# Group-norm statistics rescheduled: the sum pass runs one image earlier, and one two-column matmul reduces one image's squares together with the next image's sum

A Trainium2 kernel in raw Bass, reviewed for correctness before it was run.

## The reference

~~~python
import numpy as np
import jax
import jax.numpy as jnp
def _softmax(x, axis=-1):
    return jax.nn.softmax(x, axis=axis)
def _gelu(x):
    return jax.nn.gelu(x, approximate=True)
def _silu(x):
    return jax.nn.silu(x)
def _sigmoid(x):
    return jax.nn.sigmoid(x)
def _layernorm(x, axis=-1, eps=1e-05):
    m = jnp.mean(x, axis=axis, keepdims=True)
    v = jnp.var(x, axis=axis, keepdims=True)
    return (x - m) / jnp.sqrt(v + eps)
def _scatter_add(tgt, idx, src, axis=0):
    return tgt.at[idx].add(src)
def _segment_sum(src, seg, n):
    return jax.ops.segment_sum(src, seg, n)
kernel_name = 'mk_conv_preact_d1_conv_nchw256_r2_d849b3'
def setup_inputs(seed: int=0):
    np.random.seed(seed)
    _w = jnp.asarray
    def _rec_inputs():
        import jax
        import jax.numpy as jnp
        _gk = jax.random.key(seed)
        x = -0.0002091 + 1 * jax.random.normal(jax.random.fold_in(_gk, 1), (32, 128, 56, 56), jnp.float32)
        return x
    x = _rec_inputs()
    def _L0_conv_setup():
        import jax, jax.numpy as jnp
        import numpy as np
        THRESHOLD = 0.05
        def _quantize(weight, Wp, Wn):
            max_val = jnp.max(jnp.abs(weight))
            safe_max = jnp.where(max_val > 0, max_val, jnp.ones_like(max_val))
            w_norm = jnp.where(max_val > 0, weight / safe_max, weight)
            delta = THRESHOLD * jnp.max(jnp.abs(w_norm))
            tern = jnp.where(w_norm > delta, 1.0, jnp.where(w_norm < -delta, -1.0, 0.0)).astype(weight.dtype)
            wq = jnp.where(tern > 0, Wp[0] * tern, jnp.where(tern < 0, Wn[0] * tern, tern))
            return wq
        key = jax.random.key(seed)
        k1, k2, k3 = jax.random.split(key, 3)
        x = jax.random.normal(k1, (32, 128, 56, 56), dtype=jnp.float32)
        weight = jax.random.normal(k2, (128, 128, 3, 3), dtype=jnp.float32) * 0.05
        bias = jax.random.normal(k3, (128,), dtype=jnp.float32) * 0.01
        Wp = jnp.ones((1,), dtype=jnp.float32)
        Wn = jnp.ones((1,), dtype=jnp.float32)
        return {'x': x, 'weight': weight, 'bias': bias, 'Wp': Wp, 'Wn': Wn}
    _L0_conv_all = _L0_conv_setup()
    _L0_conv_in = {k: v for k, v in _L0_conv_all.items() if k in ('weight', 'bias', 'Wp', 'Wn')}
    del _L0_conv_all
    return {'x': x, 'L0_conv_weight': _L0_conv_in['weight'], 'L0_conv_bias': _L0_conv_in['bias'], 'L0_conv_Wp': _L0_conv_in['Wp'], 'L0_conv_Wn': _L0_conv_in['Wn']}
def reference(x, L0_conv_weight, L0_conv_bias, L0_conv_Wp, L0_conv_Wn):
    import jax
    import jax.numpy as jnp
    def _L0_conv_ref(x, weight, bias, Wp, Wn):
        import jax, jax.numpy as jnp
        import numpy as np
        THRESHOLD = 0.05
        def _quantize(weight, Wp, Wn):
            max_val = jnp.max(jnp.abs(weight))
            safe_max = jnp.where(max_val > 0, max_val, jnp.ones_like(max_val))
            w_norm = jnp.where(max_val > 0, weight / safe_max, weight)
            delta = THRESHOLD * jnp.max(jnp.abs(w_norm))
            tern = jnp.where(w_norm > delta, 1.0, jnp.where(w_norm < -delta, -1.0, 0.0)).astype(weight.dtype)
            wq = jnp.where(tern > 0, Wp[0] * tern, jnp.where(tern < 0, Wn[0] * tern, tern))
            return wq
        wq = _quantize(weight, Wp, Wn)
        out = jax.lax.conv_general_dilated(x, wq, window_strides=(1, 1), padding=((1, 1), (1, 1)), lhs_dilation=(1, 1), rhs_dilation=(1, 1), dimension_numbers=('NCHW', 'OIHW', 'NCHW'), feature_group_count=1)
        return out + bias[None, :, None, None]
    def _gn(v, G=32, eps=1e-05):
        B_, C_, H_, W_ = v.shape
        g = v.reshape(B_, G, C_ // G, H_, W_)
        m = jnp.mean(g, axis=(2, 3, 4), keepdims=True)
        s = jnp.var(g, axis=(2, 3, 4), keepdims=True)
        return ((g - m) / jnp.sqrt(s + eps)).reshape(v.shape)
    def _ln_c(v, eps=1e-06):
        m = jnp.mean(v, axis=1, keepdims=True)
        s = jnp.var(v, axis=1, keepdims=True)
        return (v - m) / jnp.sqrt(s + eps)
    def _ln_t(v, eps=1e-05):
        m = jnp.mean(v, axis=-1, keepdims=True)
        s = jnp.var(v, axis=-1, keepdims=True)
        return (v - m) / jnp.sqrt(s + eps)
    def _to_tokens(v):
        B_, C_, H_, W_ = v.shape
        return v.reshape(B_, C_, H_ * W_).transpose(0, 2, 1)
    def _from_tokens(t, like):
        B_, C_, H_, W_ = like.shape
        return t.transpose(0, 2, 1).reshape(B_, C_, H_, W_)
    x = x + _L0_conv_ref(_gn(x), L0_conv_weight, L0_conv_bias, L0_conv_Wp, L0_conv_Wn)
    return x
_drawn_inputs = setup_inputs
def setup_inputs(seed=0):
    import zlib
    import numpy as np
    out = dict(_drawn_inputs(seed))
    spreads = {}
    factors = {'L0_conv_bias': 174.019}
    for name, (base, spread) in spreads.items():
        noise = np.random.default_rng([zlib.crc32(name.encode()), seed]).standard_normal(out[name].shape)
        drawn = base * np.exp(spread * noise) if base else spread * noise
        out[name] = jnp.asarray(drawn.astype(out[name].dtype))
    for name, factor in factors.items():
        out[name] = (out[name] * factor).astype(out[name].dtype)
    return out
~~~

## The kernel before

This version passed the check below.

~~~python
from contextlib import ExitStack
import concourse.bass as bass
from concourse import mybir
P = 128
GROUPS = 32
EPS = 1e-5
THRESHOLD = 0.05
NORM_SCALE = 256.0
X_BUFS = 4
HALVES = 2
C, D, A, B = range(4)
EVEN, ODD = range(2)
HI, LO = range(2)
PSUM_BANK = 512
ALU = mybir.AluOpType
ACT = mybir.ActivationFunctionType
F16 = mybir.dt.float16
F32 = mybir.dt.float32
I32 = mybir.dt.int32
AX_X = mybir.AxisListType.X
def conv_preact_kernel(nc, x, weight, bias, wp, wn, out):
    N_IMG, CH, H, W = x.shape
    TAPS = 3
    PAIRS = H // 2
    ROWS = PAIRS // HALVES
    COLS = ROWS * W
    ROWS0 = PSUM_BANK // W
    PW = W + 2
    GROUP_N = CH // GROUPS * H * W
    assert CH == P and weight.shape == (P, P, TAPS, TAPS) and PAIRS % HALVES == 0
    assert N_IMG % X_BUFS == 0 and N_IMG >= 2 * X_BUFS
    assert ROWS0 < ROWS and (ROWS - ROWS0) * W < PSUM_BANK - 2
    x_dram = x.rearrange("n c h w -> n c (h w)")
    out_dram = out.rearrange("n c h w -> n c (h w)")
    with ExitStack() as ctx:
        def sb(name, shape, dt=F32):
            return ctx.enter_context(nc.sbuf_tensor(name, shape, dt))
        def sem(name):
            return ctx.enter_context(nc.semaphore(name))
        x_sb = [sb(f"x{b}", [P, H, W]) for b in range(X_BUFS)]
        plane = [[sb(f"plane{b}_{j}", [P, PAIRS, W]) for j in range(4)] for b in range(2)]
        parts = sb("parts", [P, 2, 4, 2, PAIRS, PW], F16)
        c_sb = sb("c_sb", [P, HALVES, ROWS, W])
        d_sb = sb("d_sb", [P, HALVES, ROWS, W])
        y_sb = [sb(f"y{b}", [P, H, W]) for b in range(2)]
        junk = sb("junk", [P, H * W], F16)
        w_raw = y_sb[1][:].rearrange("p h w -> p (h w)")[:, 0:P * TAPS * TAPS]
        w_pos = sb("w_pos", [P, P, TAPS, TAPS], F16)
        w_neg = sb("w_neg", [P, P, TAPS, TAPS], F16)
        w_sum = sb("w_sum", [P, TAPS, P], F16)
        w_mid = sb("w_mid", [P, TAPS, P], F16)
        w_comb = sb("w_comb", [P, 4, TAPS, P], F16)
        w_lhsT = sb("w_lhsT", [P, 4, TAPS, P], F16)
        ident = sb("ident", [P, P], F16)
        group_mean = sb("group_mean", [P, P])
        w_absmax = sb("w_absmax", [P, 1])
        w_max = sb("w_max", [P, 1])
        w_consts = sb("w_consts", [P, 8])
        bias_sb = sb("bias_sb", [P, 1])
        wp_sb = sb("wp_sb", [P, 1])
        wn_sb = sb("wn_sb", [P, 1])
        equal = sb("equal", [P, 1])
        differ = sb("differ", [1, 1], I32)
        no_bias = sb("no_bias", [P, 1])
        root_of_zero = sb("root_of_zero", [P, 1])
        out_scale = sb("out_scale", [P, 2, 2])
        x_sum = sb("x_sum", [P, X_BUFS])
        x_sumsq = sb("x_sumsq", [P, X_BUFS])
        negmean = sb("negmean", [P, X_BUFS])
        neg2mean = sb("neg2mean", [P, X_BUFS])
        mean = sb("mean", [P, X_BUFS])
        var_eps = sb("var_eps", [P, X_BUFS])
        std = sb("std", [P, X_BUFS])
        rstd0 = sb("rstd0", [P, X_BUFS])
        newton = sb("newton", [P, X_BUFS])
        norm_scale = sb("norm_scale", [P, X_BUFS])
        rows_ps = [[ctx.enter_context(nc.psum_tensor(f"{name}_rows{h}", [P, 2 * PSUM_BANK], F32))
                    for name in ("even", "odd")] for h in range(HALVES)]
        FIRST_COL = PSUM_BANK - ROWS0 * W
        mean_ps = rows_ps[1][ODD][:, 2 * PSUM_BANK - 1:2 * PSUM_BANK]
        var_ps = rows_ps[0][EVEN][:, 2 * PSUM_BANK - 1:2 * PSUM_BANK]
        def product_ps(h, odd, r0=0, r1=ROWS):
            return rows_ps[h][odd][:, FIRST_COL + r0 * W:FIRST_COL + r1 * W].rearrange("p (r w) -> p r w", w=W)
        x_loaded = [sem(f"x_loaded{b}") for b in range(X_BUFS)]
        prev_loaded = [sem(f"prev_loaded{b}") for b in range(X_BUFS)]
        residual_added = [[sem(f"residual_added{b}_{h}") for h in range(HALVES)] for b in range(2)]
        y_stored = [[sem(f"y_stored{b}_{h}") for h in range(HALVES)] for b in range(2)]
        w_loaded = sem("w_loaded")
        scalars_loaded = sem("scalars_loaded")
        consts_step = sem("consts_step")
        consts_ready = sem("consts_ready")
        w_max_local = sem("w_max_local")
        w_max_ready = sem("w_max_ready")
        w_step = sem("w_step")
        flag_ready = sem("flag_ready")
        scale_ready = sem("scale_ready")
        pads_zeroed = sem("pads_zeroed")
        w_comb_ready = sem("w_comb_ready")
        w_turned = sem("w_turned")
        w_ready = sem("w_ready")
        sum_ready = sem("sum_ready")
        mean_summed = sem("mean_summed")
        negmean_ready = sem("negmean_ready")
        sumsq_ready = sem("sumsq_ready")
        var_summed = sem("var_summed")
        var_ready = sem("var_ready")
        std_ready = sem("std_ready")
        rstd_ready = sem("rstd_ready")
        newton_ready = sem("newton_ready")
        scale_of_x_ready = sem("scale_of_x_ready")
        edges_ready = sem("edges_ready")
        plane_ready = [sem(f"plane_ready{j}") for j in range(4)]
        hi_ready = [sem(f"hi_ready{j}") for j in range(4)]
        lo_ready = [sem(f"lo_ready{j}") for j in range(4)]
        product_done = [sem(f"product_done{j}") for j in range(4)]
        c_ready = sem("c_ready")
        d_ready = sem("d_ready")
        even_done = sem("even_done")
        odd_done = sem("odd_done")
        def wait(eng, s, value):
            if not (isinstance(value, int) and value <= 0):
                eng.wait_ge(s, value)
        class Image:
            def __init__(self, q, j):
                self.buf = j % X_BUFS
                self.turn = q + j // X_BUFS
                self.pair = j % 2
                self.q, self.j = q, j
            def count(self, per=1, plus=0):
                return self.q * (per * X_BUFS) + (self.j * per + plus)
            def pair_turns(self, per, plus=0):
                return self.q * (per * X_BUFS // 2) + (self.j // 2 * per + plus)
            def half(self, h, per=1, plus=0):
                return self.count(HALVES * per, h * per + plus)
        def slots(p, eng, emit):
            q0 = p * N_IMG // X_BUFS
            def edge_slot(k):
                emit(*[Image(q0, k + d) if 0 <= k + d < N_IMG else None for d in range(-1, 3)])
            for k in range(-1, 2):
                edge_slot(k)
            with eng.Fori(q0, q0 + N_IMG // X_BUFS - 1) as q:
                for j in range(2, X_BUFS + 2):
                    emit(*[Image(q, j + d) for d in range(-1, 3)])
            for k in range(N_IMG - X_BUFS + 2, N_IMG + 1):
                edge_slot(k)
        def turned_ps(j):
            return rows_ps[j // 2][j % 2][:, 0:TAPS * P]
        def b_slice(img):
            return slice(img.buf, img.buf + 1)
        def part(img, j, which):
            return parts[:, img.pair, j, which, :, 1:W + 1]
        block = ctx.enter_context(nc.Block())
        @block.sync
        def _(sp):
            sp.dma_start(w_raw, weight.rearrange("o i h w -> o (i h w)")).then_inc(w_loaded, 16)
            sp.dma_start(bias_sb[:], bias.rearrange("(c a) -> c a", a=1)).then_inc(scalars_loaded, 16)
            sp.dma_start(wp_sb[:], wp.rearrange("(a b) -> a b", a=1).broadcast_to([P, 1])).then_inc(scalars_loaded, 16)
            sp.dma_start(wn_sb[:], wn.rearrange("(a b) -> a b", a=1).broadcast_to([P, 1])).then_inc(scalars_loaded, 16)
            def run(p):
                def half_of(t, h):
                    return t[:, 2 * ROWS * h:2 * ROWS * (h + 1), :].rearrange("p h w -> p (h w)")
                def in_dram(t, img, h):
                    return t[img.count(plus=-p * N_IMG)][:, h * 2 * COLS:(h + 1) * 2 * COLS]
                def load(img, h):
                    wait(sp, residual_added[img.pair][h], img.pair_turns(16, 16 - 16 * (X_BUFS // 2)))
                    sp.dma_start(half_of(x_sb[img.buf], h), in_dram(x_dram, img, h)).then_inc(x_loaded[img.buf], 16)
                def store(img, h):
                    sp.wait_ge(residual_added[img.pair][h], img.pair_turns(16, 16))
                    sp.dma_start(in_dram(out_dram, img, h), half_of(y_sb[img.pair], h)).then_inc(y_stored[img.pair][h], 16)
                def load_first_output(img):
                    for s in plane_ready + [edges_ready, sumsq_ready]:
                        sp.wait_ge(s, img.count(plus=1))
                    for h in range(HALVES):
                        sp.dma_start(half_of(x_sb[img.buf], h), in_dram(out_dram, img, h)).then_inc(prev_loaded[img.buf], 16)
                def emit(prev, now, nxt, ahead):
                    if nxt and not now:
                        load(nxt, 0)
                        load(nxt, 1)
                    if ahead:
                        load(ahead, 0)
                        load(ahead, 1)
                    if prev:
                        store(prev, 0)
                        store(prev, 1)
                    if p and nxt:
                        load_first_output(nxt)
                slots(p, sp, emit)
                for b in range(2):
                    for h in range(HALVES):
                        sp.wait_ge(y_stored[b][h], (p + 1) * N_IMG // 2 * 16)
            run(0)
            sp.wait_ge(flag_ready, 1)
            with sp.If(sp.value_load(differ[0:1, 0:1], min_val=0, max_val=1) != 0):
                run(1)
        @block.gpsimd
        def _(pool):
            nc.gpsimd.memset(group_mean[:], -1.0 / GROUP_N).then_inc(consts_step, 1)
            nc.gpsimd.memset(ident[:], 0.0).then_inc(consts_step, 1)
            pool.wait_ge(consts_step, 2)
            per = P // GROUPS
            g = group_mean[:].rearrange("p (g c) -> p g c", c=per)
            nc.gpsimd.affine_select(out=g, in_=g, compare_op=ALU.is_ge, fill=0.0, base=0,
                                    pattern=[[-per, GROUPS], [0, per]], channel_multiplier=1).then_inc(consts_step, 1)
            nc.gpsimd.affine_select(out=ident[:], in_=ident[:], compare_op=ALU.not_equal, fill=1.0, base=0,
                                    pattern=[[-1, P]], channel_multiplier=1).then_inc(consts_ready, 1)
            pool.wait_ge(consts_step, 3)
            nc.gpsimd.affine_select(out=g, in_=g, compare_op=ALU.is_ge, fill=0.0, base=per - 1,
                                    pattern=[[per, GROUPS], [0, per]], channel_multiplier=-1).then_inc(consts_ready, 1)
            pool.wait_ge(w_max_local, 1)
            nc.gpsimd.partition_all_reduce(w_max[:], w_absmax[:], P, bass.bass_isa.ReduceOp.max).then_inc(w_max_ready, 1)
            def run(p):
                def difference(img, j):
                    pool.wait_ge(x_loaded[img.buf], img.turn * 32 + 32)
                    wait(pool, lo_ready[j], img.count(plus=-1))
                    xs, u = x_sb[img.buf], plane[img.pair][j]
                    even, odd = xs[:, 0:H:2, :], xs[:, 1:H:2, :]
                    o, a, b = {D: (u[:], odd, even),
                               A: (u[:, 1:, :], odd[:, 0:PAIRS - 1, :], odd[:, 1:, :]),
                               B: (u[:, 0:PAIRS - 1, :], even[:, 0:PAIRS - 1, :], even[:, 1:, :])}[j]
                    nc.gpsimd.tensor_tensor(o, a, b, ALU.subtract).then_inc(plane_ready[j], 1)
                def add_residual(img, h):
                    written = img.half(h, 1, 1)
                    loaded = (img.turn - N_IMG // X_BUFS) * 32 + 32
                    if not isinstance(written, int):
                        written, loaded = pool.to_reg(written), pool.to_reg(loaded)
                    pool.wait_ge(consts_ready, 2)
                    pool.wait_ge(even_done, written)
                    pool.wait_ge(odd_done, written)
                    if p:
                        pool.wait_ge(prev_loaded[img.buf], loaded)
                    y, r = (t[:, 2 * ROWS * h:2 * ROWS * (h + 1), :].rearrange("p h w -> p (h w)")
                            for t in (y_sb[img.pair], x_sb[img.buf]))
                    pool.dma_start(y, r, accum_op=ALU.add).then_inc(residual_added[img.pair][h], 16)
                def emit(prev, now, nxt, ahead):
                    if prev:
                        add_residual(prev, 1)
                    if nxt:
                        difference(nxt, D)
                        difference(nxt, A)
                        difference(nxt, B)
                    if now:
                        add_residual(now, 0)
                slots(p, pool, emit)
            run(0)
            pool.wait_ge(flag_ready, 1)
            with pool.If(pool.value_load(differ[0:1, 0:1], min_val=0, max_val=1) != 0):
                run(1)
        @block.scalar
        def _(act):
            act.wait_ge(pads_zeroed, 1)
            nc.scalar.activation(root_of_zero[:], no_bias[:], ACT.Sqrt)
            def run(p):
                def turned_weights():
                    for j in range(4):
                        wait(act, product_done[j], p * N_IMG * HALVES)
                        act.wait_ge(w_turned, 4 * p + j + 1)
                        nc.scalar.activation(w_lhsT[:, j].rearrange("p k c -> p (k c)"), turned_ps(j),
                                             ACT.Copy).then_inc(w_ready, 1)
                def copy_c(img, h):
                    if p == 0:
                        act.wait_ge(scale_ready, 1)
                        act.wait_ge(scalars_loaded, 48)
                    act.wait_ge(product_done[C], img.half(h, 1, 1))
                    wait(act, odd_done, img.half(h, 1, -1))
                    nc.scalar.activation(c_sb[:, h], product_ps(h, EVEN), ACT.Identity,
                                         bias=(no_bias if p else bias_sb)[:, 0:1],
                                         scale=out_scale[:, p, 0:1]).then_inc(c_ready, 1)
                def make_hi(img, j):
                    act.wait_ge(scale_of_x_ready, img.count(plus=1))
                    act.wait_ge(plane_ready[j], img.count(plus=1))
                    if j in (A, B):
                        act.wait_ge(edges_ready, img.count(plus=1))
                    wait(act, product_done[j], img.count(HALVES, -HALVES))
                    nc.scalar.activation(part(img, j, HI), plane[img.pair][j][:], ACT.Copy,
                                         scale=norm_scale[:, b_slice(img)]).then_inc(hi_ready[j], 1)
                def sum_x(img):
                    act.wait_ge(x_loaded[img.buf], img.turn * 32 + 32)
                    nc.scalar.activation(junk[:], x_sb[img.buf][:].rearrange("p h w -> p (h w)"), ACT.Copy,
                                         accum_out=x_sum[:, b_slice(img)]).then_inc(sum_ready, 1)
                def edges(img):
                    act.wait_ge(mean_summed, img.count(plus=1))
                    b = b_slice(img)
                    nc.scalar.activation(neg2mean[:, b], mean_ps, ACT.Copy, scale=2.0)
                    nc.scalar.activation(mean[:, b], mean_ps, ACT.Copy, scale=-1.0)
                    nc.scalar.activation(negmean[:, b], mean_ps, ACT.Copy).then_inc(negmean_ready, 1)
                    act.wait_ge(negmean_ready, img.count(plus=1))
                    for j in (A, B):
                        wait(act, lo_ready[j], img.count(plus=-1))
                    xs, u = x_sb[img.buf], plane[img.pair]
                    nc.scalar.activation(u[A][:, 0, :], xs[:, 1, :], ACT.Identity, bias=mean[:, b], scale=-1.0)
                    nc.scalar.activation(u[B][:, PAIRS - 1, :], xs[:, H - 2, :], ACT.Identity,
                                         bias=negmean[:, b]).then_inc(edges_ready, 1)
                def sum_squares(img):
                    act.wait_ge(negmean_ready, img.count(plus=1))
                    nc.scalar.activation(junk[:], x_sb[img.buf][:].rearrange("p h w -> p (h w)"), ACT.Square,
                                         bias=negmean[:, b_slice(img)],
                                         accum_out=x_sumsq[:, b_slice(img)]).then_inc(sumsq_ready, 1)
                def root(img):
                    act.wait_ge(var_ready, img.count(plus=1))
                    nc.scalar.activation(std[:, b_slice(img)], var_eps[:, b_slice(img)], ACT.Sqrt).then_inc(std_ready, 1)
                def emit(prev, now, nxt, ahead):
                    if now:
                        make_hi(now, A)
                    if nxt:
                        sum_x(nxt)
                    if now:
                        copy_c(now, 0)
                        make_hi(now, B)
                    if nxt:
                        edges(nxt)
                        sum_squares(nxt)
                    if now:
                        copy_c(now, 1)
                    if nxt:
                        root(nxt)
                    if nxt and not now:
                        turned_weights()
                    if nxt:
                        make_hi(nxt, C)
                        make_hi(nxt, D)
                slots(p, act, emit)
            run(0)
            act.wait_ge(flag_ready, 1)
            with act.If(act.value_load(differ[0:1, 0:1], min_val=0, max_val=1) != 0):
                run(1)
        @block.vector
        def _(dve):
            nc.vector.memset(no_bias[:], 0.0).then_inc(pads_zeroed, 1)
            nc.vector.memset(parts[:].rearrange("p b j s r w -> p (b j s r) w")[:, :, 0:PW:PW - 1], 0.0).then_inc(pads_zeroed, 1)
            steps = [0]
            def step(ins):
                steps[0] += 1
                ins.then_inc(w_step, 1)
                dve.wait_ge(w_step, steps[0])
            dve.wait_ge(w_loaded, 16)
            pos = w_pos[:].rearrange("p c h w -> p (c h w)")
            neg = w_neg[:].rearrange("p c h w -> p (c h w)")
            nc.vector.tensor_reduce(w_absmax[:], w_raw, AX_X, ALU.max, apply_absolute_value=True).then_inc(w_max_local, 1)
            dve.wait_ge(scalars_loaded, 48)
            nc.vector.tensor_tensor(differ[:], wp_sb[0:1, :], wn_sb[0:1, :], ALU.not_equal).then_inc(flag_ready, 1)
            nc.vector.tensor_scalar(out_scale[:, 0, 0:1], wp_sb[:], 1.0 / NORM_SCALE, None, ALU.mult)
            nc.vector.tensor_scalar(out_scale[:, 0, 1:2], wp_sb[:], -1.0 / NORM_SCALE, None, ALU.mult)
            nc.vector.tensor_scalar(out_scale[:, 1, 0:1], wn_sb[:], -1.0 / NORM_SCALE, None, ALU.mult)
            nc.vector.tensor_scalar(out_scale[:, 1, 1:2], wn_sb[:], 1.0 / NORM_SCALE, None, ALU.mult).then_inc(scale_ready, 1)
            nc.vector.tensor_tensor(equal[:], wp_sb[:], wn_sb[:], ALU.is_equal)
            dve.wait_ge(w_max_ready, 1)
            col = [w_consts[:, i:i + 1] for i in range(6)]
            step(nc.vector.tensor_scalar(col[0], w_max[:], 0.0, None, ALU.is_equal))
            step(nc.vector.tensor_tensor(col[1], w_max[:], col[0], ALU.add))
            step(nc.vector.reciprocal(col[2], col[1]))
            nc.vector.tensor_scalar(w_raw, w_raw, col[2], None, ALU.mult)
            step(nc.vector.tensor_scalar(col[3], w_max[:], col[2], THRESHOLD, ALU.mult, ALU.mult))
            step(nc.vector.tensor_scalar(col[4], col[3], -1.0, None, ALU.mult))
            step(nc.vector.tensor_scalar(neg, w_raw, col[4], equal[:], ALU.is_lt, ALU.mult))
            step(nc.vector.scalar_tensor_tensor(pos, w_raw, col[3], neg, ALU.is_gt, ALU.subtract))
            nc.vector.tensor_scalar(neg, w_raw, col[4], None, ALU.is_lt)
            def combine(p):
                w = [(w_neg if p else w_pos)[:, :, kh, :].rearrange("p c k -> p k c") for kh in range(TAPS)]
                wait(dve, w_turned, 4 * p)
                step(nc.vector.tensor_tensor(w_sum[:], w[0], w[2], ALU.add))
                step(nc.vector.tensor_scalar(w_sum[:], w_sum[:], 0.5, None, ALU.mult))
                step(nc.vector.tensor_scalar(w_mid[:], w[1], 0.5, None, ALU.mult))
                nc.vector.tensor_tensor(w_comb[:, C], w_sum[:], w_mid[:], ALU.add)
                nc.vector.tensor_tensor(w_comb[:, D], w_mid[:], w_sum[:], ALU.subtract)
                nc.vector.tensor_scalar(w_comb[:, A], w[0], 1.0, None, ALU.mult)
                nc.vector.tensor_scalar(w_comb[:, B], w[2], -1.0, None, ALU.mult).then_inc(w_comb_ready, 1)
            def run(p):
                def sum_plane(img):
                    dve.wait_ge(negmean_ready, img.count(plus=1))
                    wait(dve, lo_ready[C], img.count(plus=-1))
                    xs = x_sb[img.buf]
                    nc.vector.scalar_tensor_tensor(plane[img.pair][C][:], xs[:, 0:H:2, :], neg2mean[:, b_slice(img)],
                                                   xs[:, 1:H:2, :], ALU.add, ALU.add).then_inc(plane_ready[C], 1)
                def variance(img):
                    dve.wait_ge(var_summed, img.count(plus=1))
                    by = (NORM_SCALE / 2) ** -2
                    nc.vector.tensor_scalar(var_eps[:, b_slice(img)], var_ps, -by, EPS * by,
                                            ALU.mult, ALU.add).then_inc(var_ready, 1)
                def first_rstd(img):
                    b = b_slice(img)
                    dve.wait_ge(std_ready, img.count(plus=1))
                    nc.vector.reciprocal(rstd0[:, b], std[:, b]).then_inc(rstd_ready, 1)
                def newton_factor(img):
                    b = b_slice(img)
                    dve.wait_ge(rstd_ready, img.count(plus=1))
                    nc.vector.scalar_tensor_tensor(newton[:, b], rstd0[:, b], var_eps[:, b], rstd0[:, b],
                                                   ALU.mult, ALU.mult).then_inc(newton_ready, 1)
                def scale_of_x(img):
                    b = b_slice(img)
                    dve.wait_ge(newton_ready, img.count(plus=1))
                    nc.vector.scalar_tensor_tensor(norm_scale[:, b], newton[:, b], 3.0, rstd0[:, b], ALU.subtract,
                                                   ALU.mult, reverse0=True).then_inc(scale_of_x_ready, 1)
                def make_lo(img, j):
                    dve.wait_ge(hi_ready[j], img.count(plus=1))
                    nc.vector.scalar_tensor_tensor(part(img, j, LO), plane[img.pair][j][:], norm_scale[:, b_slice(img)],
                                                   part(img, j, HI), ALU.mult, ALU.subtract).then_inc(lo_ready[j], 1)
                def y_rows(img, h, odd):
                    first = 2 * ROWS * h + odd
                    return y_sb[img.pair][:, first:first + 2 * ROWS - 1:2, :]
                def copy_d(img, h):
                    dve.wait_ge(product_done[D], img.half(h, 1, 1))
                    wait(dve, even_done, img.half(h, 1, -1))
                    nc.vector.tensor_scalar(d_sb[:, h], product_ps(h, ODD), out_scale[:, p, 1:2],
                                            (no_bias if p else bias_sb)[:, 0:1], ALU.mult, ALU.add).then_inc(d_ready, 1)
                def output_rows(img, h, odd):
                    prod, other, ready, done = ((A, d_sb, d_ready, even_done), (B, c_sb, c_ready, odd_done))[odd]
                    dve.wait_ge(product_done[prod], img.half(h, 1, 1))
                    dve.wait_ge(ready, img.half(h, 1, 1))
                    wait(dve, y_stored[img.pair][h], img.pair_turns(16))
                    nc.vector.scalar_tensor_tensor(y_rows(img, h, odd), product_ps(h, odd), out_scale[:, p, 0:1],
                                                   other[:, h], ALU.mult, ALU.add).then_inc(done, 1)
                def emit(prev, now, nxt, ahead):
                    if prev:
                        output_rows(prev, 1, ODD)
                    if now:
                        make_lo(now, A)
                        copy_d(now, 0)
                        make_lo(now, B)
                        output_rows(now, 0, EVEN)
                    if nxt:
                        sum_plane(nxt)
                        variance(nxt)
                        first_rstd(nxt)
                        newton_factor(nxt)
                        scale_of_x(nxt)
                    if now:
                        copy_d(now, 1)
                        output_rows(now, 0, ODD)
                    if nxt:
                        make_lo(nxt, C)
                        make_lo(nxt, D)
                    if now:
                        output_rows(now, 1, EVEN)
                slots(p, dve, emit)
            combine(0)
            run(0)
            with dve.If(dve.value_load(differ[0:1, 0:1], min_val=0, max_val=1) != 0):
                combine(1)
                run(1)
        @block.tensor
        def _(pe):
            def run(p):
                def turn_weights():
                    pe.wait_ge(w_comb_ready, p + 1)
                    for s in (even_done, odd_done):
                        wait(pe, s, p * N_IMG * HALVES)
                    for j in range(4):
                        for kw in range(TAPS):
                            ins = nc.tensor.matmul(turned_ps(j)[:, kw * P:(kw + 1) * P], w_comb[:, j, kw, :], ident[:],
                                                   start=True, stop=True)
                        ins.then_inc(w_turned, 1)
                def sum_groups(img, of, ready, to, read, done):
                    pe.wait_ge(ready, img.count(plus=1))
                    wait(pe, read, img.count())
                    nc.tensor.matmul(to, group_mean[:], of[:, b_slice(img)], start=True, stop=True).then_inc(done, 1)
                def multiply(img, h, prod):
                    if h == 0:
                        pe.wait_ge(lo_ready[prod], img.count(plus=1))
                    if prod in (C, D):
                        wait(pe, {C: even_done, D: odd_done}[prod], img.half(h, 1, -1))
                    else:
                        pe.wait_ge({A: c_ready, B: d_ready}[prod], img.half(h, 1, 1))
                    odd = prod in (D, B)
                    for kw in range(TAPS):
                        for which in (HI, LO):
                            first, last = (kw, which) == (0, HI), (kw, which) == (TAPS - 1, LO)
                            for r0, r1 in ((0, ROWS0), (ROWS0, ROWS)):
                                ins = nc.tensor.matmul(product_ps(h, odd, r0, r1), w_lhsT[:, prod, kw, :],
                                                       parts[:, img.pair, prod, which, h * ROWS + r0:h * ROWS + r1, kw:kw + W],
                                                       start=first and prod in (C, D), stop=last,
                                                       skip_group_check=prod in (A, B))
                    ins.then_inc(product_done[prod], 1)
                def emit(prev, now, nxt, ahead):
                    if now:
                        if not prev:
                            pe.wait_ge(w_ready, 4 * p + 4)
                            pe.wait_ge(pads_zeroed, 2)
                        pe.wait_ge(var_ready, now.count(plus=1))
                        multiply(now, 0, C)
                        multiply(now, 0, D)
                    if nxt:
                        wait(pe, odd_done, now.half(0) if now else nxt.half(0))
                        sum_groups(nxt, x_sum, sum_ready, mean_ps, negmean_ready, mean_summed)
                    if nxt and not now:
                        turn_weights()
                    if now:
                        multiply(now, 1, C)
                        multiply(now, 0, A)
                        if nxt:
                            pe.wait_ge(negmean_ready, nxt.count(plus=1))
                        multiply(now, 1, D)
                    if nxt:
                        wait(pe, even_done, now.half(0, 1, 1) if now else nxt.half(0))
                        sum_groups(nxt, x_sumsq, sumsq_ready, var_ps, var_ready, var_summed)
                    if now:
                        multiply(now, 0, B)
                        multiply(now, 1, A)
                        multiply(now, 1, B)
                slots(p, pe, emit)
            pe.wait_ge(consts_ready, 2)
            run(0)
            pe.wait_ge(flag_ready, 1)
            with pe.If(pe.value_load(differ[0:1, 0:1], min_val=0, max_val=1) != 0):
                run(1)
_INS = ['x', 'L0_conv_weight', 'L0_conv_bias', 'L0_conv_Wp', 'L0_conv_Wn']
def kernel(**inputs):
    import numpy as _np
    import concourse.bacc as _bacc
    from concourse import mybir as _mybir
    from concourse.bass_utils import run_bass_kernel_spmd as _run
    nc = _bacc.Bacc("TRN2", target_bir_lowering=False, num_devices=1)
    arrays, args = {}, []
    for name in _INS:
        a = _np.ascontiguousarray(inputs[name])
        arrays[f"in_{name}_dram"] = a
        args.append(nc.dram_tensor(f"in_{name}_dram", a.shape, _mybir.dt.from_np(a.dtype), kind="ExternalInput").ap())
    shape = inputs['x'].shape
    args.append(nc.dram_tensor("out_0_dram", shape, _mybir.dt.float32, kind="ExternalOutput").ap())
    conv_preact_kernel(nc, *args)
    r = _run(nc, [arrays], core_ids=[0])
    return r.results[0]["out_0_dram"]
~~~

## The change

The change moves the sum of image k+2 into slot k. A single matmul over `sums[:, img.buf, 0:2]` then produces the variance of image k+1 and the mean of image k+2. Only images 0 and 1 still get a separate mean matmul, through `first_mean_ps`. With the mean known a slot ahead, `edges`, `sum_squares` and `sum_plane` can start earlier in the slot, and one PE wait in the middle of the slot disappears.

~~~diff
--- before.py
+++ after.py
@@ -63,10 +63,9 @@
         differ = sb("differ", [1, 1], I32)
         no_bias = sb("no_bias", [P, 1])
         root_of_zero = sb("root_of_zero", [P, 1])
         out_scale = sb("out_scale", [P, 2, 2])
-        x_sum = sb("x_sum", [P, X_BUFS])
-        x_sumsq = sb("x_sumsq", [P, X_BUFS])
+        sums = sb("sums", [P, X_BUFS, 2])
         negmean = sb("negmean", [P, X_BUFS])
         neg2mean = sb("neg2mean", [P, X_BUFS])
         mean = sb("mean", [P, X_BUFS])
         var_eps = sb("var_eps", [P, X_BUFS])
@@ -76,10 +75,11 @@
         norm_scale = sb("norm_scale", [P, X_BUFS])
         rows_ps = [[ctx.enter_context(nc.psum_tensor(f"{name}_rows{h}", [P, 2 * PSUM_BANK], F32))
                     for name in ("even", "odd")] for h in range(HALVES)]
         FIRST_COL = PSUM_BANK - ROWS0 * W
-        mean_ps = rows_ps[1][ODD][:, 2 * PSUM_BANK - 1:2 * PSUM_BANK]
-        var_ps = rows_ps[0][EVEN][:, 2 * PSUM_BANK - 1:2 * PSUM_BANK]
+        var_ps = rows_ps[0][EVEN][:, 2 * PSUM_BANK - 2:2 * PSUM_BANK - 1]
+        mean_ps = rows_ps[0][EVEN][:, 2 * PSUM_BANK - 1:2 * PSUM_BANK]
+        first_mean_ps = rows_ps[1][ODD][:, 2 * PSUM_BANK - 1:2 * PSUM_BANK]
         def product_ps(h, odd, r0=0, r1=ROWS):
             return rows_ps[h][odd][:, FIRST_COL + r0 * W:FIRST_COL + r1 * W].rearrange("p (r w) -> p r w", w=W)
         x_loaded = [sem(f"x_loaded{b}") for b in range(X_BUFS)]
         prev_loaded = [sem(f"prev_loaded{b}") for b in range(X_BUFS)]
@@ -98,12 +98,12 @@
         w_comb_ready = sem("w_comb_ready")
         w_turned = sem("w_turned")
         w_ready = sem("w_ready")
         sum_ready = sem("sum_ready")
-        mean_summed = sem("mean_summed")
+        first_mean_summed = sem("first_mean_summed")
         negmean_ready = sem("negmean_ready")
         sumsq_ready = sem("sumsq_ready")
-        var_summed = sem("var_summed")
+        summed = sem("summed")
         var_ready = sem("var_ready")
         std_ready = sem("std_ready")
         rstd_ready = sem("rstd_ready")
         newton_ready = sem("newton_ready")
@@ -171,15 +171,15 @@
                     for s in plane_ready + [edges_ready, sumsq_ready]:
                         sp.wait_ge(s, img.count(plus=1))
                     for h in range(HALVES):
                         sp.dma_start(half_of(x_sb[img.buf], h), in_dram(out_dram, img, h)).then_inc(prev_loaded[img.buf], 16)
-                def emit(prev, now, nxt, ahead):
+                def emit(prev, now, nxt, far):
                     if nxt and not now:
                         load(nxt, 0)
                         load(nxt, 1)
-                    if ahead:
-                        load(ahead, 0)
-                        load(ahead, 1)
+                    if far:
+                        load(far, 0)
+                        load(far, 1)
                     if prev:
                         store(prev, 0)
                         store(prev, 1)
                     if p and nxt:
@@ -230,9 +230,9 @@
                         pool.wait_ge(prev_loaded[img.buf], loaded)
                     y, r = (t[:, 2 * ROWS * h:2 * ROWS * (h + 1), :].rearrange("p h w -> p (h w)")
                             for t in (y_sb[img.pair], x_sb[img.buf]))
                     pool.dma_start(y, r, accum_op=ALU.add).then_inc(residual_added[img.pair][h], 16)
-                def emit(prev, now, nxt, ahead):
+                def emit(prev, now, nxt, far):
                     if prev:
                         add_residual(prev, 1)
                     if nxt:
                         difference(nxt, D)
@@ -274,51 +274,67 @@
                     nc.scalar.activation(part(img, j, HI), plane[img.pair][j][:], ACT.Copy,
                                          scale=norm_scale[:, b_slice(img)]).then_inc(hi_ready[j], 1)
                 def sum_x(img):
                     act.wait_ge(x_loaded[img.buf], img.turn * 32 + 32)
+                    wait(act, sumsq_ready, img.count())
                     nc.scalar.activation(junk[:], x_sb[img.buf][:].rearrange("p h w -> p (h w)"), ACT.Copy,
-                                         accum_out=x_sum[:, b_slice(img)]).then_inc(sum_ready, 1)
+                                         accum_out=sums[:, (img.buf - 1) % X_BUFS, 1:2]).then_inc(sum_ready, 1)
+                def take_mean(img, first):
+                    if first:
+                        act.wait_ge(first_mean_summed, 2 * p + img.j + 1)
+                    else:
+                        act.wait_ge(summed, img.count())
+                        act.wait_ge(var_ready, img.count())
+                    b, ps = b_slice(img), first_mean_ps if first else mean_ps
+                    nc.scalar.activation(neg2mean[:, b], ps, ACT.Copy, scale=2.0)
+                    nc.scalar.activation(mean[:, b], ps, ACT.Copy, scale=-1.0)
+                    nc.scalar.activation(negmean[:, b], ps, ACT.Copy).then_inc(negmean_ready, 1)
                 def edges(img):
-                    act.wait_ge(mean_summed, img.count(plus=1))
+                    act.wait_ge(negmean_ready, img.count(plus=1))
                     b = b_slice(img)
-                    nc.scalar.activation(neg2mean[:, b], mean_ps, ACT.Copy, scale=2.0)
-                    nc.scalar.activation(mean[:, b], mean_ps, ACT.Copy, scale=-1.0)
-                    nc.scalar.activation(negmean[:, b], mean_ps, ACT.Copy).then_inc(negmean_ready, 1)
-                    act.wait_ge(negmean_ready, img.count(plus=1))
                     for j in (A, B):
                         wait(act, lo_ready[j], img.count(plus=-1))
                     xs, u = x_sb[img.buf], plane[img.pair]
                     nc.scalar.activation(u[A][:, 0, :], xs[:, 1, :], ACT.Identity, bias=mean[:, b], scale=-1.0)
                     nc.scalar.activation(u[B][:, PAIRS - 1, :], xs[:, H - 2, :], ACT.Identity,
                                          bias=negmean[:, b]).then_inc(edges_ready, 1)
                 def sum_squares(img):
                     act.wait_ge(negmean_ready, img.count(plus=1))
+                    act.wait_ge(sum_ready, img.count(plus=1))
                     nc.scalar.activation(junk[:], x_sb[img.buf][:].rearrange("p h w -> p (h w)"), ACT.Square,
                                          bias=negmean[:, b_slice(img)],
-                                         accum_out=x_sumsq[:, b_slice(img)]).then_inc(sumsq_ready, 1)
+                                         accum_out=sums[:, img.buf, 0:1]).then_inc(sumsq_ready, 1)
                 def root(img):
                     act.wait_ge(var_ready, img.count(plus=1))
                     nc.scalar.activation(std[:, b_slice(img)], var_eps[:, b_slice(img)], ACT.Sqrt).then_inc(std_ready, 1)
-                def emit(prev, now, nxt, ahead):
+                def emit(prev, now, nxt, far):
+                    first_slot, second_slot = not now and not prev, now and not prev
                     if now:
                         make_hi(now, A)
-                    if nxt:
+                    if first_slot:
                         sum_x(nxt)
+                    if first_slot or second_slot:
+                        take_mean(nxt, True)
+                    if nxt:
+                        edges(nxt)
+                        sum_squares(nxt)
                     if now:
                         copy_c(now, 0)
                         make_hi(now, B)
-                    if nxt:
-                        edges(nxt)
-                        sum_squares(nxt)
-                    if now:
+                        if far:
+                            sum_x(far)
                         copy_c(now, 1)
                     if nxt:
                         root(nxt)
-                    if nxt and not now:
+                    if now and far:
+                        take_mean(far, False)
+                    if first_slot:
                         turned_weights()
                     if nxt:
                         make_hi(nxt, C)
                         make_hi(nxt, D)
+                    if first_slot:
+                        sum_x(far)
                 slots(p, act, emit)
             run(0)
             act.wait_ge(flag_ready, 1)
             with act.If(act.value_load(differ[0:1, 0:1], min_val=0, max_val=1) != 0):
@@ -371,9 +387,9 @@
                     xs = x_sb[img.buf]
                     nc.vector.scalar_tensor_tensor(plane[img.pair][C][:], xs[:, 0:H:2, :], neg2mean[:, b_slice(img)],
                                                    xs[:, 1:H:2, :], ALU.add, ALU.add).then_inc(plane_ready[C], 1)
                 def variance(img):
-                    dve.wait_ge(var_summed, img.count(plus=1))
+                    dve.wait_ge(summed, img.count(plus=1))
                     by = (NORM_SCALE / 2) ** -2
                     nc.vector.tensor_scalar(var_eps[:, b_slice(img)], var_ps, -by, EPS * by,
                                             ALU.mult, ALU.add).then_inc(var_ready, 1)
                 def first_rstd(img):
@@ -408,18 +424,20 @@
                     dve.wait_ge(ready, img.half(h, 1, 1))
                     wait(dve, y_stored[img.pair][h], img.pair_turns(16))
                     nc.vector.scalar_tensor_tensor(y_rows(img, h, odd), product_ps(h, odd), out_scale[:, p, 0:1],
                                                    other[:, h], ALU.mult, ALU.add).then_inc(done, 1)
-                def emit(prev, now, nxt, ahead):
+                def emit(prev, now, nxt, far):
                     if prev:
                         output_rows(prev, 1, ODD)
                     if now:
                         make_lo(now, A)
                         copy_d(now, 0)
+                    if nxt:
+                        sum_plane(nxt)
+                    if now:
                         make_lo(now, B)
                         output_rows(now, 0, EVEN)
                     if nxt:
-                        sum_plane(nxt)
                         variance(nxt)
                         first_rstd(nxt)
                         newton_factor(nxt)
                         scale_of_x(nxt)
@@ -448,12 +466,22 @@
                         for kw in range(TAPS):
                             ins = nc.tensor.matmul(turned_ps(j)[:, kw * P:(kw + 1) * P], w_comb[:, j, kw, :], ident[:],
                                                    start=True, stop=True)
                         ins.then_inc(w_turned, 1)
-                def sum_groups(img, of, ready, to, read, done):
-                    pe.wait_ge(ready, img.count(plus=1))
-                    wait(pe, read, img.count())
-                    nc.tensor.matmul(to, group_mean[:], of[:, b_slice(img)], start=True, stop=True).then_inc(done, 1)
+                def sum_first_mean(img):
+                    pe.wait_ge(sum_ready, img.count(plus=1))
+                    wait(pe, negmean_ready, img.count())
+                    nc.tensor.matmul(first_mean_ps, group_mean[:], sums[:, (img.buf - 1) % X_BUFS, 1:2],
+                                     start=True, stop=True).then_inc(first_mean_summed, 1)
+                def sum_groups(img, after):
+                    pe.wait_ge(sumsq_ready, img.count(plus=1))
+                    wait(pe, var_ready, img.count())
+                    if after:
+                        pe.wait_ge(sum_ready, after.count(plus=1))
+                        pe.wait_ge(negmean_ready, after.count())
+                    n = 2 if after else 1
+                    nc.tensor.matmul(rows_ps[0][EVEN][:, 2 * PSUM_BANK - 2:2 * PSUM_BANK - 2 + n], group_mean[:],
+                                     sums[:, img.buf, 0:n], start=True, stop=True).then_inc(summed, 1)
                 def multiply(img, h, prod):
                     if h == 0:
                         pe.wait_ge(lo_ready[prod], img.count(plus=1))
                     if prod in (C, D):
@@ -469,31 +497,35 @@
                                                        parts[:, img.pair, prod, which, h * ROWS + r0:h * ROWS + r1, kw:kw + W],
                                                        start=first and prod in (C, D), stop=last,
                                                        skip_group_check=prod in (A, B))
                     ins.then_inc(product_done[prod], 1)
-                def emit(prev, now, nxt, ahead):
-                    if now:
-                        if not prev:
-                            pe.wait_ge(w_ready, 4 * p + 4)
-                            pe.wait_ge(pads_zeroed, 2)
+                def emit(prev, now, nxt, far):
+                    first_slot, second_slot = not now and not prev, now and not prev
+                    if first_slot:
+                        wait(pe, odd_done, nxt.half(0))
+                        wait(pe, even_done, nxt.half(0))
+                        sum_first_mean(nxt)
+                        turn_weights()
+                        sum_groups(nxt, None)
+                    if second_slot:
+                        pe.wait_ge(w_ready, 4 * p + 4)
+                        pe.wait_ge(pads_zeroed, 2)
+                    if now:
                         pe.wait_ge(var_ready, now.count(plus=1))
+                        if prev and nxt:
+                            pe.wait_ge(negmean_ready, nxt.count(plus=1))
                         multiply(now, 0, C)
                         multiply(now, 0, D)
-                    if nxt:
-                        wait(pe, odd_done, now.half(0) if now else nxt.half(0))
-                        sum_groups(nxt, x_sum, sum_ready, mean_ps, negmean_ready, mean_summed)
-                    if nxt and not now:
-                        turn_weights()
-                    if now:
+                        if second_slot:
+                            sum_first_mean(nxt)
                         multiply(now, 1, C)
                         multiply(now, 0, A)
-                        if nxt:
+                        if second_slot:
                             pe.wait_ge(negmean_ready, nxt.count(plus=1))
                         multiply(now, 1, D)
-                    if nxt:
-                        wait(pe, even_done, now.half(0, 1, 1) if now else nxt.half(0))
-                        sum_groups(nxt, x_sumsq, sumsq_ready, var_ps, var_ready, var_summed)
-                    if now:
+                        if nxt:
+                            pe.wait_ge(even_done, now.half(0, 1, 1))
+                            sum_groups(nxt, far)
                         multiply(now, 0, B)
                         multiply(now, 1, A)
                         multiply(now, 1, B)
                 slots(p, pe, emit)
~~~

## The check

The check is the build for the chip, then a run in the instruction-level simulator with its race detector on. The run must end, and the outputs must be finite and agree with the reference within bounds. The ways it can end:

A. it passes
B. a data race: two accesses to the same memory (SBUF, PSUM or DRAM) that nothing orders, a PSUM bank conflict among them
C. a semaphore race: a wait that different increments can meet, or an increment or clear that is not ordered with a wait and can change what the wait sees
D. deadlock or hang: instructions wait on each other for ever, whether the build finds the cycle, the simulator stops, or the run times out
E. NaN or inf turns up in an output or on the way
F. wrong values: finite, but they differ from the reference by more than the check allows
G. a read of memory that was never written or still holds another tile's data, or an access out of bounds
H. the build refuses the kernel: no space, an operand or instruction that the hardware rules do not allow, or a check of the builder such as low-precision accumulation
I. the chip stops the program with an error

## The review, before the run

Slots run k = -1..32. Slots -1, 0, 1 and 30..32 are unrolled, and seven `Fori` trips of four cover 2..29. `Wp == Wn` in the inputs, so only p = 0 executes. The counts below also hold for p = 1.

**Shared PSUM bank (least trusted place).** `var_ps` and `mean_ps` are columns 1022 and 1023 of `rows_ps[0][EVEN]`. That is the bank holding product columns 512..791 (C then A, half 0). The Trainium skill's PSUM page says a starting matmul clears the written bits of its whole bank, and that any two engines touching one bank collide, two reads included.
- From slot 0 on, `sum_groups` starts only after `pe.wait_ge(even_done, now.half(0, 1, 1))`. C and A of that half are then accumulated and read, so the clear harms nothing.
- DVE reads column 1022 after `summed`. ACT reads column 1023 only after `act.wait_ge(var_ready, img.count())`, so the two reads do not overlap.
- The next C into the bank waits for `var_ready >= k+1`, and under `if prev and nxt` for `negmean_ready >= k+2`. Slot 0 skips the second wait, but image 1's mean is in `first_mean_ps`. Slot 31 skips it, but slot 30 called `sum_groups(31, None)` with n = 1.
- Overwriting column 1023 waits for `negmean_ready >= after.count()`, that is, the previous mean has been taken.

**`first_mean_ps`** is bank 1 of `rows_ps[1][ODD]`. The weight transposes use bank 0. Image 1's write waits for `negmean_ready >= 1`. `multiply(now, 1, D)` in slot 0 waits for `negmean_ready >= 2`.

**`sums` indexing.** `sum_x(i)` writes row (i-1)%4, column 1. `sum_squares(i)` writes row i%4, column 0. `sum_groups(i, i+1)` reads row i%4 and waits for `sumsq_ready >= i+1` and `sum_ready >= i+2`, so both columns are written. Reuse four images later follows ACT's waits on `summed` and `var_ready`.

**Counts.**
- `sum_ready`: images 0 and 1 in slot -1, then k+2 in slot k.
- `negmean_ready`: image 0 in slot -1, images 1 and 2 in slot 0, then k+2.
- `summed`: image 0, then k+1 in slot k, so `take_mean(k+2)` waiting for k+2 sees exactly `sum_groups(k+1, k+2)`.
- `first_mean_summed`: two per pass, against `2 * p + img.j + 1`.

Each has one incrementing engine, in image order. The following increment also sits behind the waiters: for example, `take_mean(k+2)` waits for `variance(k+1)`, which DVE issues after `sum_plane(k+1)`.

**Deadlock, slot -1.** `sum_x(0)` feeds the first mean. PE then turns the weights, which needs only DVE's `combine`, and reduces squares. `root`, `turned_weights`, `make_hi` and `sum_x(1)` follow. No cycle.

**Deadlock, slot 0.** ACT blocks in `take_mean(1)` until PE finishes C and D of half 0. C and D need the lo parts, `w_ready` and `var_ready` from slot -1, and `sum_first_mean(1)` behind them needs `sum_ready >= 2`.

**Deadlock, general slot.** `sum_groups` needs `sum_x(k+2)`. That follows `copy_c(k, 0)`, which needs C(k,0) and `odd_done` from slot k-1, and needs x_loaded for k+2. SP's load waits for the residual of image k-2, issued by Pool in slot k-1. `even_done(k,0)` needs `make_lo(k,B)`, which waits for nothing from slot k's `sum_groups`. No cycle.

**`junk`.** `sum_x` waits for `sumsq_ready >= img.count()`, and `sum_squares` waits for `sum_ready >= img+1`. Both write orders are explicit.

**`x_sb` and planes.** `sum_plane` still waits for `lo_ready[C]`, and `negmean_ready` carries the x load transitively. `edges` keeps its `lo_ready` waits and now waits for `negmean_ready` first. Loads are unchanged.

**Tail.** In slot 30 `far` is None, so `sum_x` and `take_mean` are skipped and n = 1. In slot 32 `prev` exists, so `first_slot` is false.

**Build.** Columns 1022..1023 stay within one bank, the operand is `[P, 2]` fp32, and SBUF use and semaphore count are unchanged. No name from the old version is left. The extra register-valued waits in the loop use the same form as before.

**Numerics.** The formulas, signs and fp32 accumulators are the same as before.

Chances: A 91, B 3, C 1.5, D 2, E 0.3, F 1, G 0.5, H 0.6, I 0.1.

Forecast: A.

## The result

The version passed the check.

## An earlier try

An earlier version of this change failed with a data race:

~~~text
RaceCondition: Single-core race (core 0)
WRITE(junk) without proper synchronization with prior op WRITE(junk) which is Activation instruction #23, but this WRITE is only synchronized with Activation instructions through #20.
Prior Instruction I-912 : ACT Activation wait:S[sum_ready]>=2 out=[dt.float16@junk_set:[[3136, 128], [1, 3136]], dt.float32@sums_set+2:[[8, 128], [1, 1]]] in=[dt.float32@x1_set:[[3136, 128], [1, 3136]], dt.float32@negmean_set+1:[[4, 128], [1, 1]], 1, 0] func=ActivationFunctionType.Square  update:S[sumsq_ready]++1
Current Instruction I-923 : ACT Activation wait:S[sumsq_ready]>=1 out=[dt.float16@junk_set:[[3136, 128], [1, 3136]], dt.float32@sums_set+3:[[8, 128], [1, 1]]] in=[dt.float32@x2_set:[[3136, 128], [1, 3136]], 0, 1, 0] func=ActivationFunctionType.Copy  update:S[sum_ready]++1
~~~

From that version to this one:

~~~diff
--- before.py
+++ after.py
@@ -275,7 +275,7 @@
                                          scale=norm_scale[:, b_slice(img)]).then_inc(hi_ready[j], 1)
                 def sum_x(img):
                     act.wait_ge(x_loaded[img.buf], img.turn * 32 + 32)
-                    wait(act, sumsq_ready, img.count(plus=-1))
+                    wait(act, sumsq_ready, img.count())
                     nc.scalar.activation(junk[:], x_sb[img.buf][:].rearrange("p h w -> p (h w)"), ACT.Copy,
                                          accum_out=sums[:, (img.buf - 1) % X_BUFS, 1:2]).then_inc(sum_ready, 1)
                 def take_mean(img, first):
@@ -283,6 +283,7 @@
                         act.wait_ge(first_mean_summed, 2 * p + img.j + 1)
                     else:
                         act.wait_ge(summed, img.count())
+                        act.wait_ge(var_ready, img.count())
                     b, ps = b_slice(img), first_mean_ps if first else mean_ps
                     nc.scalar.activation(neg2mean[:, b], ps, ACT.Copy, scale=2.0)
                     nc.scalar.activation(mean[:, b], ps, ACT.Copy, scale=-1.0)
@@ -322,10 +323,10 @@
                         if far:
                             sum_x(far)
                         copy_c(now, 1)
-                        if far:
-                            take_mean(far, False)
                     if nxt:
                         root(nxt)
+                    if now and far:
+                        take_mean(far, False)
                     if first_slot:
                         turned_weights()
                     if nxt:
~~~

## Why

**`junk`: the place an earlier try decides.** Both full-image passes on ACT write `junk`. In code order in slot 0, `sum_squares(nxt)` for image 1 comes first, then `copy_c(now, 0)` and `make_hi(now, B)`, then `sum_x(far)` for image 2.

The operands in the tool message identify the pair. The prior write reads `x1_set` and writes `sums_set+2`, which is row 1, column 0. The current write reads `x2_set` and writes `sums_set+3`, which is row 1, column 1. In the earlier try, `wait(act, sumsq_ready, img.count(plus=-1))` gave `sumsq_ready>=1` for image 2, which only `sum_squares(0)` needs to meet. `sum_squares(1)` makes the semaphore 2.

This version waits for `img.count()`, which is 2. Running on the same engine was not enough for the detector: it called the write synchronized only "through #20", while the prior writer is #23.

**Reads of the shared bank.** `var_ps` and `mean_ps` are columns 1022 and 1023 of `rows_ps[0][EVEN]`, both in its second bank. DVE reads one and ACT the other after the same matmul. The Trainium skill's PSUM page counts two reads of one bank by different engines as a collision. `act.wait_ge(var_ready, img.count())` puts ACT's read after DVE's. `root(nxt)`, now earlier in ACT's code, waits for the same number, because `nxt.count(plus=1)` equals `far.count()`. Without both, `summed` alone would release both readers together (not run).

**Writes into that bank.** With `W` = 56, rows 9..13 of half 0 occupy columns 512..791 there.
- `sum_groups` uses `start=True`, which clears the bank's written bits. From slot 0 on it follows `pe.wait_ge(even_done, now.half(0, 1, 1))`, when C plus A has already been read. Placed between C and A, it would make A overwrite C in those columns (not run).
- The next C waits for `var_ready`, and under `if prev and nxt` for `negmean_ready` of `nxt`. The second wait names ACT's read of column 1023 directly. C's own wait on `lo_ready[C]` also comes after that read, because `make_hi(nxt, C)` follows `take_mean(far, False)` in ACT's code, so whether the second wait is needed is not run.
- Slot 0 may skip that wait because image 1's mean is in `first_mean_ps`. Slot 31 has no `nxt`, and slot 30 reduced one column only.

**Both columns written.** `sum_x(i)` writes row `(i - 1) % 4`, column 1, and `sum_squares(i)` writes row `i % 4`, column 0. `sum_groups(i, i+1)` reads row `i % 4` after waiting on both semaphores.

**Slot -1 without a cycle.** In ACT's code `root(0)` precedes `sum_x(1)`. On PE, `sum_groups(nxt, None)` therefore does not wait for image 1. Passing `far` there would make PE wait for `sum_x(1)`, while ACT, stopped earlier at `root(0)`, waits for the variance that PE has not summed (not run).

**General slot.** ACT issues `sum_x(k+2)` before `copy_c(k, 1)`, and PE needs it only at `sum_groups`. The load of image k+2 waits for the residual of image k-2, which Pool issues by slot k-1.

**Not settled.** Three edits separate the earlier try from this version, and the message covers only the `junk` wait. Whether the `var_ready` wait or the move of `take_mean` was needed is not run. `Wp` and `Wn` are both ones, so the body of `run(1)` was built but not executed.

## On a chip

No chip run is shown. The Trainium skill's PSUM page says a collision returns wrong data and completes with an error status, so the order of ACT's and DVE's reads in the shared bank matters on silicon too; the code provides that order through `var_ready`. Real timing and the `run(1)` branch remain untested.

## The review in hindsight

The forecast of A was right. Its longest step closed the shared bank with named waits: `var_ready` between the DVE and ACT reads, `even_done` before `sum_groups`, and `negmean_ready` before the next C, with slots 0, 30 and 31 checked as exceptions.

The review named the shared bank as the least trusted place. The earlier try failed instead at `junk`, which the review closed in one line: "`sum_x` waits for `sumsq_ready >= img.count()`, and `sum_squares` waits for `sum_ready >= img+1`. Both write orders are explicit." That is correct, but it puts no number on the pair.

Image 2 gives it: the last `junk` writer before `sum_x(2)` is `sum_squares(1)`, which raises `sumsq_ready` to 2, and the wait asks for exactly 2. An argument of `plus=-1` looks equally explicit and is a race, so this was a place to count.

## What to carry to other kernels

When a pass moves to an earlier slot, a wait that stood between it and the last writer of its scratch buffer may now come after it, so recount each wait against that writer, even on one engine: here `sum_x` moved ahead of `root`, whose wait on `var_ready` had ordered the two ACT writes of `junk`, and a new wait one too low was a race between them. When two results move into one PSUM bank, order their readers on different engines as well as the writes, because read against read also collides there.
